# A change to a kernel

A Trainium2 kernel in raw Bass. Each change is traced through the code before it is run; then its result is given, and at the end why.

## The inputs

The reference program's inputs, by name, type and shape:

~~~text
x: float32 [1, 1024, 128]
cond_1024: float32 [1, 128]
ctx_1024: float32 [1, 6404, 128]
L0_xcond_q_mu: float32 [1, 1, 128]
L0_xcond_q_logsig: float32 [1, 1, 128]
L0_xcond_lnkv_g: float32 [128]
L0_xcond_lnkv_b: float32 [128]
L0_xcond_lnq_g: float32 [128]
L0_xcond_lnq_b: float32 [128]
L0_xcond_lnm_g: float32 [128]
L0_xcond_lnm_b: float32 [128]
L0_xcond_lnp_g: float32 [128]
L0_xcond_lnp_b: float32 [128]
L0_xcond_wk: float32 [128, 128]
L0_xcond_bk: float32 [128]
L0_xcond_wv: float32 [128, 128]
L0_xcond_bv: float32 [128]
L0_xcond_wq: float32 [128, 128]
L0_xcond_bq: float32 [128]
L0_xcond_wu: float32 [128, 128]
L0_xcond_bu: float32 [128]
L0_xcond_w1: float32 [128, 128]
L0_xcond_b1: float32 [128]
L0_xcond_w2: float32 [128, 128]
L0_xcond_b2: float32 [128]
L0_ffn_ln1_w: float32 [128]
L0_ffn_ln1_b: float32 [128]
L0_ffn_q_w: float32 [128, 128]
L0_ffn_q_b: float32 [128]
L0_ffn_k_w: float32 [128, 128]
L0_ffn_k_b: float32 [128]
L0_ffn_v_w: float32 [128, 128]
L0_ffn_v_b: float32 [128]
L0_ffn_o_w: float32 [128, 128]
L0_ffn_o_b: float32 [128]
L0_ffn_ln2_w: float32 [128]
L0_ffn_ln2_b: float32 [128]
L0_ffn_router_w: float32 [128, 16]
L0_ffn_fc1_w: float32 [16, 128, 512]
L0_ffn_fc1_b: float32 [16, 512]
L0_ffn_fc2_w: float32 [16, 512, 128]
L0_ffn_fc2_b: float32 [16, 128]
L1_xcond_ln1_w: float32 [128]
L1_xcond_ln1_b: float32 [128]
L1_xcond_ln2_w: float32 [128]
L1_xcond_ln2_b: float32 [128]
L1_xcond_Wq: float32 [1024, 128]
L1_xcond_Wkv: float32 [2048, 128]
L1_xcond_Wo: float32 [128, 1024]
L1_ffn_rW1: float32 [128, 256]
L1_ffn_rb1: float32 [256]
L1_ffn_rW2: float32 [256, 4]
L1_ffn_rb2: float32 [4]
L1_ffn_We1: float32 [4, 128, 512]
L1_ffn_be1: float32 [4, 512]
L1_ffn_We2: float32 [4, 512, 128]
L1_ffn_be2: float32 [4, 128]
~~~

## The kernel

This version passes the check below. Parts that the changes do not touch are left out, as marked.

~~~python
import concourse.bass as bass
from concourse import mybir
from contextlib import ExitStack
F32 = mybir.dt.float32
F32R = mybir.dt.float32r
BF16 = mybir.dt.bfloat16
U32 = mybir.dt.uint32
ALU = mybir.AluOpType
ACT = mybir.ActivationFunctionType
AX = mybir.AxisListType.X
ds = bass.ds
P = 128
# ... lines 13 to 16 left out
CT = CTX // P
# ... lines 18 to 51 left out
SQUARE = ["L0_xcond_wk", "L0_xcond_wv", "L0_xcond_wq", "L0_xcond_wu", "L0_xcond_w1", "L0_xcond_w2",
# ... lines 53 to 55 left out
        self.sem, self.total = sem, 0
# ... lines 57 to 65 left out
        self.ps = ctx.enter_context(nc.psum_tensor("banks", [P, 8, 512], F32))
# ... lines 67 to 82 left out
def load_constants(k, A, before):
    loaded, made = k.sig("constants_loaded"), k.sig("constants_made")
    with k.nc.Block() as block:
# ... lines 86 to 93 left out
        def _(pool):
            pool.memset(k.ident[:], 0.0).then_inc(made.sem, 1)
            pool.memset(k.ones[:], 1.0).then_inc(made.sem, 1)
            pool.memset(k.half[:], -0.5).then_inc(made.sem, 1)
            pool.wait_ge(made.sem, made.at(3))
            pool.affine_select(out=k.ident[:], in_=k.ident[:], compare_op=ALU.not_equal, fill=1.0, base=0,
                               pattern=[[-1, P]], channel_multiplier=1).then_inc(made.sem, 1)
            pool.wait_ge(made.sem, made.at(4))
    loaded.total += 64
    made.total += 4
# ... lines 104 to 130 left out
def transpose_rows(k, src, dst, gain=None, shift=None):
    turned, kept = k.sig("turned"), k.sig("turned_kept")
    with k.nc.Block() as block:
# ... lines 134 to 146 left out
        def _(act):
# ... lines 148 to 150 left out
            else:
                act.activation(dst[:, 512:1024], k.ps[:, 1, :], ACT.Identity, bias=shift,
                               scale=gain).then_inc(kept.sem, 1)
# ... lines 154 to 184 left out
def split_columns(k, v, bank, bias, scale, whole, high, low):
    keep(k, v, v.tensor_scalar(whole, bank, bias, scale, ALU.add, ALU.mult))
    keep(k, v, v.tensor_copy(high, whole))
    keep(k, v, v.tensor_tensor(low, whole, high.bitcast(F32), ALU.subtract))
# ... lines 189 to 196 left out
def normalise_context(k, pieces):
    VECTOR = 1
    varied, rooted, shifted, normed = (k.sig("context_" + name) for name in ("varied", "rooted", "shifted", "normed"))
    loaded = [k.sig(f"context_loaded_{n}") for n in range(len(pieces))]
    constants = k.sig("constants_loaded")
    with k.nc.Block() as block:
# ... lines 203 to 206 left out
        def _(v):
            def shift(n):
                piece, parts, a, tiles = pieces[n]
                v.wait_ge(rooted.sem, rooted.at(n + 1))
                v.scalar_tensor_tensor(out=k.shift[0:parts, a:a + tiles], in0=k.moments[0:parts, a:a + tiles, 0],
                                       scalar=-1.0, in1=k.stat[0:parts, 2, a:a + tiles], op0=ALU.mult,
                                       op1=ALU.mult).then_inc(shifted.sem, 1)
# ... lines 214 to 238 left out
        def _(act):
            for n, (piece, parts, a, tiles) in enumerate(pieces):
                act.wait_ge(shifted.sem, shifted.at(n + 1))
                for t in range(VECTOR if tiles > VECTOR else 0, tiles):
                    last = act.activation(piece[:, t, :], piece[:, t, :], ACT.Identity,
                                          bias=k.shift[0:parts, a + t:a + t + 1],
                                          scale=k.stat[0:parts, 2, a + t:a + t + 1])
                last.then_inc(normed.sem, 1)
            act.wait_ge(normed.sem, normed.at(len(pieces)))
    for s in (varied, rooted, shifted, normed):
        s.total += len(pieces)
def slot_keys_values(k, rows, rest, k_high, k_low, values):
# ... lines 251 to 256 left out
    with ExitStack() as ctx:
# ... lines 258 to 264 left out
        with nc.Block() as block:
            def number(i):
# ... lines 267 to 269 left out
            def stage_and_keep(act, i, r, tiles, parts):
                at = REST0 if i is None else i * W
                if not early(i):
                    act.wait_ge(turned_s.sem, turned_s.at(-1) + number(i))
# ... lines 274 to 276 left out
                act.wait_ge(turned_s.sem, turned_s.at(1) + number(i))
                act.activation(k.zT[:, ds(at, width(tiles, parts))], turned[:, 0:width(tiles, parts)],
                               ACT.Copy).then_inc(kept_s.sem, 1)
            def keep_high(act, i, r, tiles, parts):
                act.wait_ge(keys_s.sem, keys_s.at(1) + number(i))
# ... lines 282 to 286 left out
            def first(i):
                return isinstance(i, int) and i == 0
            def turn(pe, i, r, tiles, parts):
                pe.wait_ge(staged_s.sem, staged_s.at(1) + number(i))
                if not first(i):
                    pe.wait_ge(kept_s.sem, kept_s.at(0) + number(i))
                    pe.wait_ge(input_s.sem, input_s.at(0) + number(i))
# ... lines 294 to 297 left out
            def project(pe, i, r, tiles, parts):
                pe.wait_ge(input_s.sem, input_s.at(1) + number(i))
                if not first(i):
                    pe.wait_ge(high_s.sem, high_s.at(0) + number(i))
                    pe.wait_ge(low_s.sem, low_s.at(0) + number(i))
# ... lines 303 to 305 left out
                if not first(i):
                    pe.wait_ge(stored_s.sem, stored_s.at(0) + number(i))
# ... lines 308 to 311 left out
            def take_input(v, i, r, tiles, parts):
                v.wait_ge(kept_s.sem, kept_s.at(1) + number(i))
                if not early(i):
                    v.wait_ge(values_s.sem, values_s.at(-1) + number(i))
# ... lines 316 to 318 left out
            def keep_low_and_values(v, i, r, tiles, parts):
                v.wait_ge(high_s.sem, high_s.at(1) + number(i))
                to = CT * P if i is None else i * W
                high = k_high[:, ds(to, width(tiles, parts))]
                v.scalar_tensor_tensor(out=k_low[:, ds(to, width(tiles, parts))], in0=keys[:, 0:width(tiles, parts)],
                                       scalar=k.col("L0_xcond_bk"), in1=high.bitcast(F32), op0=ALU.add,
                                       op1=ALU.subtract).then_inc(low_s.sem, 1)
                v.wait_ge(values_s.sem, values_s.at(1) + number(i))
# ... lines 327 to 347 left out
            def _(pe):
                steps(pe, turn, project)
# ... lines 350 to 372 left out
def slot_scores_and_updates(k, k_high, k_low, values, q_high, q_low, total, meanwhile):
# ... lines 374 to 378 left out
    with ExitStack() as ctx:
# ... lines 380 to 384 left out
        update = k.ps[:, 4:6, :]
# ... lines 386 to 397 left out
        with nc.Block() as block:
# ... lines 399 to 425 left out
            def _(pe):
# ... lines 427 to 436 left out
                def add(i, r, parts):
                    first, final = isinstance(i, int) and i == 0, isinstance(i, int) and i == CT
                    pe.wait_ge(scaled_s.sem, scaled_s.at(1) + i)
                    pe.wait_ge(probs_s.sem, probs_s.at(1) + i)
                    for c in range(2):
                        last = pe.matmul(update[:, c, :], value[0:parts, r, :], probs[0:parts, r, c * 512:(c + 1) * 512],
                                         start=first, stop=final)
# ... lines 444 to 484 left out
            def _(act):
                def step(i, r, parts):
# ... lines 487 to 490 left out
                    act.activation(probs[0:parts, r, :], scores[r][0:parts].rearrange("p b c -> p (b c)"), ACT.Exp,
                                   bias=small[0:parts, r, 1:2], scale=SLOT_SCALE,
# ... lines 493 to 537 left out
def slot_attention(k, A, whole=True):
    with ExitStack() as ctx:
# ... lines 540 to 563 left out
        with k.nc.Block() as block:
            @block.scalar
            def _(act):
                act.activation(sigma[:], k.row("L0_xcond_q_logsig"), ACT.Exp).then_inc(exp_s.sem, 1)
# ... lines 568 to 609 left out
def causal_parts(k, xaT, spare, context, queries_by_row, keys_by_row, values, zeros, mask, peaks, sent):
    nc = k.nc
    S = {name: k.sig("parts_" + name) for name in ("cleared", "laid", "projected", "whole", "high", "low", "zeroed")}
    scale = 0
    with nc.Block() as block:
        @block.gpsimd
        def _(pool):
            pool.memset(queries_by_row[:].bitcast(F32), 0.0).then_inc(S["cleared"].sem, 1)
            pool.memset(keys_by_row[:].bitcast(F32), 0.0).then_inc(S["cleared"].sem, 1)
            pool.memset(values[:], 0.0).then_inc(S["cleared"].sem, 1)
            pool.memset(mask[:], 0.0).then_inc(S["cleared"].sem, 1)
            pool.memset(peaks[:], NEG).then_inc(S["cleared"].sem, 1)
            pool.memset(zeros[:], 0.0).then_inc(S["zeroed"].sem, 1)
            pool.wait_ge(S["cleared"].sem, S["cleared"].at(5))
            pool.memset(keys_by_row[:, :, :, ONE:ONE + 1].bitcast(F32), 1.0).then_inc(S["laid"].sem, 1)
            pool.memset(values[:, :, :, HD0:HD0 + 1], 1.0).then_inc(S["laid"].sem, 1)
            pool.affine_select(out=mask[:], in_=mask[:], compare_op=ALU.is_ge, fill=NEG, base=0, pattern=[[-1, P]],
# ... lines 627 to 634 left out
        first = SQUARE.index("L0_ffn_q_w")
        assert SQUARE[first:first + 3] == ["L0_ffn_q_w", "L0_ffn_k_w", "L0_ffn_v_w"]
# ... lines 637 to 640 left out
        def _(pe):
            for t in range(TT):
                pe.matmul(k.ps[:, t, 0:3 * D], xaT[:, t * P:(t + 1) * P],
                          k.squares[:, first:first + 3, :].rearrange("p n d -> p (n d)"), start=True,
                          stop=True).then_inc(S["projected"].sem, 1)
        @block.vector
        def _(v):
            v.wait_ge(S["laid"].sem, S["laid"].at(3))
            for n, half in enumerate(halves):
# ... lines 650 to 654 left out
                v.tensor_tensor(values[:, half, :, 0:HD0], by_head(k.ps[:, half, 2 * D:3 * D]),
                                by_head(k.row("L0_ffn_v_b").unsqueeze(1).to_broadcast([P, 4, D])),
                                ALU.add).then_inc(S["low"].sem, 1)
                for m, (whole, rows, high, low) in enumerate(((context, queries_by_row, HIGH, MIXED),
                                                              (spare, keys_by_row, HIGH, OTHER))):
                    v.wait_ge(S["high"].sem, S["high"].at(2 * n + m + 1))
                    v.tensor_tensor(rows[:, half, :, low:low + HD0], by_head(whole[:, half, :]),
                                    rows[:, half, :, high:high + HD0].bitcast(F32),
                                    ALU.subtract).then_inc(S["low"].sem, 1)
            v.wait_ge(S["low"].sem, S["low"].at(6))
        @block.scalar
        def _(act):
            act.wait_ge(S["laid"].sem, S["laid"].at(3))
            for n, half in enumerate(halves):
                for m, (whole, rows, other) in enumerate(((context, queries_by_row, OTHER),
# ... lines 670 to 673 left out
                    act.activation(flat(rows[:, half, :, other:other + HD0]), source,
                                   ACT.Copy).then_inc(S["high"].sem, 1)
    for name, n in (("cleared", 5), ("laid", 3), ("projected", TT), ("whole", 4), ("high", 4), ("low", 6),
                    ("zeroed", 1)):
        S[name].total += n
def causal_order():
# ... lines 680 to 682 left out
    order = [("queries", 0), ("keys", 0)] + [("fill", 0) + f for f in fills] + [("shift", 0)]
    for g in range(NG):
        ahead = [("queries", g + 1), ("keys", g + 1)] + [("fill", g + 1) + f for f in fills] if g + 1 < NG else []
# ... lines 686 to 704 left out
def causal_attention(k, xaT, spare, context, sent):
    nc = k.nc
    with ExitStack() as ctx:
# ... lines 708 to 721 left out
        S = {name: k.sig("causal_" + name) for name in (
            "made", "taken_vector", "taken_scalar", "piece", "peaked", "negated", "selected", "added", "kept",
# ... lines 724 to 728 left out
        place = {unit: n for n, unit in enumerate(units)}
        by_vector = [unit for unit in units if unit[0] in ("fill", "back")]
        by_scalar = [unit for unit in units if unit[0] not in ("fill", "back")]
# ... lines 732 to 737 left out
        fills_of_group = sum(unit[:2] == ("fill", 0) for unit in units)
        heads = lambda pair: slice(2 * pair, 2 * pair + 2)
        group_columns = lambda g: slice(g * GROUP, (g + 1) * GROUP)
        def wait(engine, name, n):
            if n > 0:
                engine.wait_ge(S[name].sem, n)
        def slot(unit):
            return ring[place[unit] % SLOTS]
        def wait_taken(engine, unit):
            wait(engine, *taken[unit])
        def wait_made(engine, unit):
            wait(engine, "made", place[unit] + 1)
        with nc.Block() as block:
            @block.tensor
            def _(pe):
                def turn(unit, rows):
                    for t in range(TT):
                        last = pe.transpose(slot(unit)[:, t // 4, t % 4 * P:(t % 4 + 1) * P], rows(t), k.ident[:])
                    last.then_inc(S["made"].sem, 1)
                def fill(unit, g, t, a, b, pair):
                    for n in range(2):
                        h = slice(PART * (2 * pair + n), PART * (2 * pair + n) + USED)
                        last = pe.matmul(slot(unit)[:, n, 0:b - a], queries[g % 2][h, t * P:(t + 1) * P],
                                         keys[g % 2][h, a:b], start=True, stop=True)
                    last.then_inc(S["made"].sem, 1)
                def score(unit, g, j, a, b, pair):
                    for n in range(2):
                        h = slice(PART * (2 * pair + n), PART * (2 * pair + n) + USED)
                        last = pe.matmul(slot(unit)[:, n, 0:b - a], keys[g % 2][h, j * P:(j + 1) * P],
                                         queries[g % 2][h, j * P + a:j * P + b], start=True, stop=True)
                    last.then_inc(S["made"].sem, 1)
# ... lines 769 to 780 left out
                for unit in order:
                    kind, g = unit[:2]
                    if kind == "keep":
                        continue
                    if kind == "add":
                        add(*unit[1:])
                        continue
                    if place[unit] >= SLOTS:
                        wait_taken(pe, units[place[unit] - SLOTS])
                    if kind == "queries":
                        turn(unit, lambda t: queries_by_row[:, t, group_columns(g), :].bitcast(F32)
                             .rearrange("p h c -> p (h c)"))
                    elif kind == "keys":
                        turn(unit, lambda t: keys_by_row[:, t, group_columns(g), :].bitcast(F32)
                             .rearrange("p h c -> p (h c)"))
                    elif kind == "fill":
                        wait_taken(pe, ("keys", g))
                        fill(unit, *unit[1:])
                    elif kind == "shift":
                        wait(pe, "negated", g + 1)
                        turn(unit, lambda t: queries_by_row[:, t, group_columns(g), :].bitcast(F32)
# ... lines 802 to 805 left out
                    elif kind == "back":
                        wait(pe, "kept", g + 1)
                        turn(unit, lambda t: out_sb[:, t * P:(t + 1) * P])
            @block.vector
            def _(v):
                def fill(unit, g, t, a, b, pair):
# ... lines 812 to 814 left out
                    if whole:
                        last = v.reduce_max(peaks[:, t, heads(pair), a // 512], slot(unit)[:, :, 0:whole], axis=AX)
                    if diagonal:
                        turn = 2 * t + pair
                        if turn >= 4:
                            wait(v, *taken["fill", g, t - 2, (t - 2) // 4 * 512, (t - 1) * P, pair])
                        for n in range(2):
                            last = v.tensor_tensor_reduce(
                                out=masked[:, 2 * (turn % 4) + n, :], in0=slot(unit)[:, n, whole:whole + P], in1=mask[:], scale=1.0,
# ... lines 824 to 826 left out
                def negate(g):
                    wait(v, *taken[by_vector[[n for n, u in enumerate(by_vector) if u[:2] == ("fill", g)][-1]]])
                    v.reduce_max(peak[:], peaks[:], axis=AX).then_inc(S["peaked"].sem, 1)
                    wait(v, "peaked", g + 1)
                    v.tensor_scalar(queries_by_row[:, :, group_columns(g), ONE], peak[:], -1.0, None,
                                    ALU.mult).then_inc(S["negated"].sem, 1)
                def back(unit, g):
                    wait_made(v, unit)
                    rows = slot(unit).rearrange("p b (t h c) -> p (b t) h c", t=4, h=GROUP)
# ... lines 836 to 841 left out
                for unit in order:
                    if unit[0] == "fill":
                        fill(unit, *unit[1:])
# ... lines 845 to 850 left out
            def _(act):
                def keep(unit, tile):
                    wait_made(act, unit)
                    act.activation(tile[:].rearrange("p (b c) -> p b c", b=2), slot(unit),
                                   ACT.Copy).then_inc(S["taken_scalar"].sem, 1)
                def exponential(unit, g, j, a, b, pair):
# ... lines 857 to 859 left out
                    act.activation(probs[:, j % 3, heads(pair), a:b], slot(unit)[:, :, 0:b - a], ACT.Exp,
                                   scale=float(HD0) ** -0.5).then_inc(S["taken_scalar"].sem, 1)
# ... lines 862 to 874 left out
            def _(pool):
                for g in range(NG):
                    for j in range(TT):
                        wait(pool, "taken_scalar", first_score[g, j])
                        diagonal = probs[:, j % 3, :, 0:P]
                        pool.affine_select(out=diagonal, in_=diagonal, compare_op=ALU.is_ge, fill=0.0, base=0,
                                           pattern=[[0, GROUP], [1, P]],
                                           channel_multiplier=-1).then_inc(S["selected"].sem, 1)
def route(k, xt, xtT, router, weights, scatter, gather):
    nc = k.nc
    with ExitStack() as ctx:
# ... lines 886 to 888 left out
        place = sb("best_place", [P, TT, 8], U32)
# ... lines 890 to 893 left out
        before = sb("chosen_before", [P, TT + 1, 2 * E0])
        location = sb("location", [P, TT, 2 * E0])
        product = sb("route_product", [P, TT, 2 * E0])
        kept = sb("kept", [P, TT, 2])
        slot = sb("slot", [P, TT, 2])
# ... lines 899 to 901 left out
        made, ready = k.sig("route_constants"), k.sig("route_counted")
        exp_s = k.sig("route_exponential")
        with nc.Block() as block:
            @block.gpsimd
            def _(pool):
                pool.iota(expert[:], [[1, E0]], base=0, channel_multiplier=0,
                          allow_small_or_imprecise_dtypes=True).then_inc(made.sem, 1)
                pool.iota(spare[:], [[2 * P, TT], [1, 2]], base=E0 * CAP, channel_multiplier=2,
                          allow_small_or_imprecise_dtypes=True).then_inc(made.sem, 1)
                pool.memset(upper[:], 1.0).then_inc(made.sem, 1)
                pool.wait_ge(made.sem, made.at(3))
                pool.affine_select(out=upper[:], in_=upper[:], compare_op=ALU.is_ge, fill=0.0, base=0,
                                   pattern=[[1, P]], channel_multiplier=-1).then_inc(made.sem, 1)
                pool.wait_ge(made.sem, made.at(4))
# ... lines 916 to 922 left out
            def _(v):
                v.wait_ge(ready.sem, ready.at(TT))
                keep(k, v, v.tensor_copy(logits[:].rearrange("p t e -> p (t e)"), k.ps[:, 0, 0:TT * E0]))
                for t in range(TT):
                    keep(k, v, v.max(best[:, t, :], logits[:, t, :]))
                    keep(k, v, v.max_index(place[:, t, :], best[:, t, :], logits[:, t, :]))
                keep(k, v, v.tensor_copy(placef[:], place[:, :, 0:2]))
                keep(k, v, v.tensor_tensor(probs[:], logits[:], best[:, :, 0:1].to_broadcast([P, TT, E0]),
                                           ALU.subtract))
        made.total += 4
        ready.total += TT
        with nc.Block() as block:
            @block.scalar
            def _(act):
                act.activation(probs[:], probs[:], ACT.Exp).then_inc(exp_s.sem, 1)
# ... lines 938 to 953 left out
        with nc.Block() as block:
# ... lines 955 to 961 left out
            def _(v):
# ... lines 963 to 970 left out
                keep(k, v, v.tensor_tensor(product[:], location[:], chosen[:], ALU.mult))
                keep(k, v, v.reduce_sum(slot[:], both(product), axis=AX))
                keep(k, v, v.reduce_sum(kept[:], both(chosen), axis=AX))
                for n in range(2):
                    keep(k, v, v.tensor_tensor(product[:, :, n * E0:(n + 1) * E0], probs[:],
                                               chosen[:, :, n * E0:(n + 1) * E0], ALU.mult))
                keep(k, v, v.reduce_sum(weights[:], both(product), axis=AX))
# ... lines 978 to 982 left out
                keep(k, v, v.scalar_tensor_tensor(out=flat(slot), in0=flat(placef), scalar=float(CAP), in1=flat(slot),
                                                  op0=ALU.mult, op1=ALU.add))
                keep(k, v, v.tensor_tensor(slot[:], slot[:], kept[:], ALU.mult))
                keep(k, v, v.tensor_copy(gather[:], slot[:]))
                keep(k, v, v.tensor_scalar(kept[:], kept[:], -1.0, 1.0, ALU.mult, ALU.add))
                keep(k, v, v.tensor_tensor(spare[:], spare[:], kept[:], ALU.mult))
                keep(k, v, v.tensor_tensor(slot[:], slot[:], spare[:], ALU.add))
                keep(k, v, v.tensor_copy(scatter[:], slot[:]))
# ... lines 991 to 995 left out
    S = {name: k.sig("expert_" + name) for name in (
        "sent", "rows", "biases", "bias_scaled", "turned", "input", "up", "gelu", "down", "scaled", "stored", "back")}
# ... lines 998 to 1162 left out
def dense_experts(k, A):
    nc = k.nc
    S = {name: k.sig("dense_" + name) for name in (
        "loaded", "router_up", "router_gelu", "router_down", "up", "gelu", "down", "added", "counted")}
    with ExitStack() as ctx:
# ... lines 1168 to 1179 left out
        place = sb("dense_place", [P, TT, 8], U32)
# ... lines 1181 to 1201 left out
        with nc.Block() as block:
# ... lines 1203 to 1222 left out
            def _(v):
# ... lines 1224 to 1229 left out
                for t in range(TT):
                    keep(k, v, v.max(best[:, t, :], logits[:, t, :]))
                    keep(k, v, v.max_index(place[:, t, :], best[:, t, :], logits[:, t, :]))
                keep(k, v, v.tensor_copy(placef[:], place[:, :, 0:2]))
# ... lines 1234 to 1239 left out
        with nc.Block() as block:
            @block.scalar
            def _(act):
                act.activation(probs[:], probs[:], ACT.Exp).then_inc(S["counted"].sem, 1)
# ... lines 1244 to 1309 left out
                        v.scalar_tensor_tensor(out=k.x[:, t, :],
                                               in0=k.ps[:, 4 + 2 * (e % 2) + t // 4, t % 4 * P:(t % 4 + 1) * P],
                                               scalar=probs[:, t, e:e + 1], in1=k.x[:, t, :], op0=ALU.mult,
                                               op1=ALU.add).then_inc(S["added"].sem, 1)
def latents_turned(k):
    with ExitStack() as ctx:
        normed = k.sb("latents_normed", [P, TT, D], ctx=ctx)
        layernorm_rows(k, k.x[:], normed[:])
        layernorm_rows(k, normed[:], normed[:])
        transpose_rows(k, normed, k.zT[:, LAT0:REST0], k.col("L1_xcond_ln2_w"), k.col("L1_xcond_ln2_b"))
    with k.nc.Block() as block:
        @block.vector
        def _(v):
            modulation, lat = k.stat[:, 0, 0:1], k.zT[:, LAT0:REST0]
            keep(k, v, v.tensor_scalar(modulation, k.col("cond_1024"), 1.0, None, ALU.add))
            keep(k, v, v.tensor_scalar(lat, lat, modulation, k.col("cond_1024"), ALU.mult, ALU.add))
            for part in (k.zT[:, 0:LAT0], k.zT[:, REST0:KEYS]):
                keep(k, v, v.tensor_scalar(part, part, k.col("L1_xcond_ln1_w"), k.col("L1_xcond_ln1_b"),
                                           ALU.mult, ALU.add))
PAIRS = H1 // 2
BLOCK = 4 * P
BLOCKS = -(-KEYS // BLOCK)
TILES = KEYS // P
STEPS1 = TILES // 2
RING1 = BLOCKS + 3
assert TILES % 2 == 0 and STEPS1 == 2 * (BLOCKS - 1) + 1 and KEYS - TILES * P == REST
CHUNKS = 8
# ... lines 1337 to 1343 stand in the diff
        lanes[head].insert(place[head], ("fill", head))
    return [turn for both in zip(*lanes) for turn in both]
def perceiver_order():
    order = [("queries", 0), ("queries", 1), ("produce", 0, 0, None, None)]
    for b in range(BLOCKS):
        if b + 1 < BLOCKS:
            order.append(("produce", 0, b + 1, None, None))
        else:
            order.append(("produce", 1, 0, 0, 0))
        order += [("fill", 0, b, t) for t in range(TT)]
    order += [("peak", 0), ("shift", 0)]
    for g in range(PAIRS):
        more, most = g + 1 < PAIRS, g + 2 < PAIRS
        ahead = [("fill", g + 1, b, t) for b in range(BLOCKS) for t in range(TT)] if more else []
        for s in range(STEPS1 + 1):
            tiles = (2 * s, 2 * s + 1) if s < STEPS1 else (TILES,)
            parts = [(i, c) for i in tiles for c in range(2)]
            for i, c in parts:
                order.append(("scores", g, i, c, ahead.pop(0) if ahead and s < STEPS1 else None))
            if ahead and s in FIFTH:
                order.append(ahead.pop(0))
            if s % 2 == 1 and s < 2 * (BLOCKS - 2):
                order.append(("produce", g + 1 if more else None, s // 2 + (1 if s < EXTRA else 2), g, s // 2 + 1))
            elif s == EXTRA and more:
                order.append(("produce", g + 1, s // 2 + 1, None, None))
            elif s == 2 * (BLOCKS - 2) + 1:
                order.append(("produce", None, None, g, BLOCKS - 1))
            elif s == STEPS1 and more:
                order += [("peak", g + 1), ("shift", g + 1)]
                if most:
                    order.append(("queries", g + 2))
                order.append(("produce", g + 2 if most else None, 0, g + 1, 0))
            if s == 0:
                if g:
                    order += [("denominators", g - 1), ("add", g - 1, TILES), ("evacuate", g - 1)]
            else:
                order += [("add", g, 2 * s - 2), ("add", g, 2 * s - 1)]
            order += [("sum", g, i, c) for i, c in parts]
            if 1 <= s <= CHUNKS and g:
                order.append(("invert", g - 1, s - 1))
            if s == CHUNKS and g:
                order.append(("scale", g - 1))
            if s == CHUNKS + 2 and g:
                order.append(("output", g - 1))
        assert not ahead
    g = PAIRS - 1
    order += [("denominators", g), ("add", g, TILES), ("evacuate", g)]
    order += [("invert", g, n) for n in range(CHUNKS)] + [("scale", g), ("output", g)]
    return order
# ... lines 1393 to 1399 stand in the diff
    entries = [e for e in order if e[0] in ringed]
    place = {e: n for n, e in enumerate(entries)}
    number = {}
    for kind in ("queries", "scores", "shift", "denominators", "output", "add", "peak", "evacuate", "invert", "scale"):
        number.update({e: n + 1 for n, e in enumerate([e for e in order if e[0] == kind])})
    highs = {e: n + 1 for n, e in enumerate([e for e in order if e[0] == "produce" and e[1] is not None])}
    made_values = {e: n + 1 for n, e in enumerate([e for e in order if e[0] == "produce" and e[3] is not None])}
    keys_of = {e[1:3]: n for e, n in highs.items()}
    values_of = {e[3:5]: n for e, n in made_values.items()}
    fills = []
    for e in order:
        if e[0] == "fill":
            fills.append(e)
        elif e[0] == "scores" and e[4] is not None:
            fills.append(e[4])
    fill_number = {e: n for n, e in enumerate(fills)}
    by_pool = lambda i, c: c == 1
    sums = [e for e in order if e[0] == "sum"]
    sum_number = {e[1:]: n + 1 for n, e in enumerate([e for e in sums if not by_pool(*e[2:])])}
# ... lines 1419 to 1425 stand in the diff
        k_low = k.sb("pair_k_low", [P, RING1, BLOCK], F32R, ctx=ctx)
        values = k.sb("pair_values", [P, 2, 4, P], ctx=ctx)
        q_high = [k.sb("pair_q_high", [P, TOKENS], F32R, ctx=ctx) for _ in range(2)]
        q_low = [k.sb("pair_q_low", [P, TOKENS], F32R, ctx=ctx) for _ in range(2)]
        q_shift = [k.sb("pair_q_shift", [P, TOKENS], F32R, ctx=ctx) for _ in range(2)]
        one_rows = k.sb("pair_one_rows", [P, P], F32R, ctx=ctx)
        probs = k.sb("pair_probs", [P, 2, 2, 2, 2, 512], ctx=ctx)
        total = k.sb("pair_total", [P, 2, 512], ctx=ctx)
        pooled = k.sb("pair_total_pool", [P, 3, 512], ctx=ctx)
        raw = k.sb("pair_output", [P, TOKENS], ctx=ctx)
        inverse = k.sb("pair_inverse", [P, TOKENS], ctx=ctx)
        peaks = k.sb("pair_peaks", [P, 2, TT, BLOCKS], ctx=ctx)
        peak = k.sb("pair_peak_columns", [P, P + TT], ctx=ctx)
        wq = k.sb("pair_wq", [P, 2, P], ctx=ctx)
        wk = k.sb("pair_wk", [P, 2, P], ctx=ctx)
        wv = k.sb("pair_wv", [P, 2, P], ctx=ctx)
        wo = k.sb("pair_wo", [P, 2, P], ctx=ctx)
        ring = [k.ps[:, 2 * n:2 * n + 2, :] for n in range(2)]
        out = k.ps[:, 4:6, :]
        latents = k.zT[:, LAT0:REST0]
        heads = (slice(0, HD1), slice(HD1, P))
        def wait(engine, name, n):
            if n > 0:
                engine.wait_ge(S[name].sem, n)
        def slot(e):
            return ring[place[e] % 2]
        def wait_made(engine, e):
            wait(engine, "made", place[e] + 1)
# ... lines 1454 to 1466 left out
        def probs_of(i):
            s = i // 2
            return probs[:, s % 2, i % 2]
# ... lines 1470 to 1476 left out
        with nc.Block() as block:
            @block.vector
            def _(v):
                v.memset(one_rows[:].bitcast(F32), 0.0).then_inc(S["cleared"].sem, 1)
                v.memset(peak[:], 0.0).then_inc(S["cleared"].sem, 1)
                wait(v, "cleared", 2)
                for row in (0, HD1):
                    v.memset(one_rows[row:row + 1].bitcast(F32), 1.0).then_inc(S["cleared"].sem, 1)
                wait(v, "cleared", 4)
        with nc.Block() as block:
            @block.sync
            def _(sp):
                def load_first(g):
                    for tile, name, n, cols in ((wq, "wq", 2 * g, heads[0]), (wq, "wq", 2 * g + 1, heads[1]),
                                                (wk, "wk", g, slice(0, P)), (wv, "wv", g, slice(0, P))):
                        sp.dma_start(tile[:, g % 2, cols], A[name][n, :, cols]).then_inc(S[("weights_even", "weights_odd")[g % 2]].sem, 16)
                def load_last(g):
                    for n, head in enumerate(heads):
                        sp.dma_start(wo[head, g % 2, :], A["wo"][2 * g + n, head, :]).then_inc(S[("wo_even", "wo_odd")[g % 2]].sem, 16)
                for g in range(2):
                    load_first(g)
                    load_last(g)
                for g in range(2, PAIRS):
                    wait_made(sp, [e for e in made_values if e[3:5] == (g - 2, BLOCKS - 1)][0])
                    load_first(g)
                    wait_made(sp, ("output", g - 2))
                    load_last(g)
# ... lines 1504 to 1510 stand in the diff
                    old = entries[n]
                    if old[0] == "queries":
                        wait(pe, "qlow", number[old])
                    elif old[0] == "produce":
                        if old in highs:
                            wait(pe, "low", highs[old])
# ... lines 1517 to 1523 stand in the diff
                        wait(pe, "denominated", number[old])
                    elif old[0] == "output":
                        wait(pe, "joined", number[old])
                def queries(e, g):
                    wait_free(e)
                    wait(pe, ("weights_even", "weights_odd")[g % 2], LOADS * (g // 2 + 1))
                    for c in range(2):
                        last = pe.matmul(slot(e)[:, c, :], wq[:, g % 2, :], latents[:, c * 512:(c + 1) * 512],
                                         start=True, stop=True)
                    last.then_inc(S["made"].sem, 1)
                def produce(e, kg, kb, vg, vb):
                    wait_free(e)
                    if kg is not None:
                        wait(pe, ("weights_even", "weights_odd")[kg % 2], LOADS * (kg // 2 + 1))
                        last = pe.matmul(slot(e)[:, 0, 0:width(kb)], wk[:, kg % 2, :],
                                         k.zT[:, kb * BLOCK:kb * BLOCK + width(kb)], start=True, stop=True)
                    if vg is not None:
                        wait(pe, ("weights_even", "weights_odd")[vg % 2], LOADS * (vg // 2 + 1))
                        for t in range(-(-width(vb) // P)):
                            a, n = vb * BLOCK + t * P, min(P, width(vb) - t * P)
                            last = pe.matmul(slot(e)[0:n, 1, t * P:(t + 1) * P], k.zT[:, a:a + n], wv[:, vg % 2, :],
                                             start=True, stop=True)
                    last.then_inc(S["made"].sem, 1)
                def fill(f, head):
                    g, b, t = f[1:]
                    if head == 0:
                        wait(pe, "qhigh", number["queries", g])
                        wait(pe, "high", keys_of[g, b])
                    wait(pe, "peaked", 2 * fills_before(f) + (head + 1 if g else 2))
                    pe.matmul(fill_banks(f)[:, head, 0:width(b)], q_high[g % 2][heads[head], t * P:(t + 1) * P],
# ... lines 1554 to 1560 stand in the diff
                    r, columns = key_columns(g, i)
                    if i % 4 == 0 and c == 0:
                        wait(pe, "low", keys_of[g, i // 4])
                    n = parts_of(i)
                    cols = slice(c * 512, (c + 1) * 512)
                    def product(head, m):
                        left = (one_rows[heads[head], 0:n], k_high[heads[head], r, columns],
                                k_low[heads[head], r, columns], k_high[heads[head], r, columns])[m]
                        right = (q_shift, q_high, q_high, q_low)[m][g % 2][heads[head], cols]
                        return pe.matmul(slot(e)[0:n, head, :], left, right, start=m == 0, stop=m == 3)
# ... lines 1571 to 1584 stand in the diff
                    if i % 4 == 0:
                        wait(pe, "valued", values_of[g, i // 4])
                    if i == 0:
                        wait(pe, "evacuated", g)
                        wait(pe, "peaked", 2 * fill_number["fill", 0, BLOCKS - 1, TT - 1] + 2)
                    for c in range(2):
                        for head in range(2):
                            last = pe.matmul(out[heads[head], c, :], values[0:n, (g * BLOCKS + i // 4) % 2, i % 4, heads[head]],
                                             probs_of(i)[0:n, c, head, :], start=i == 0, stop=i == TILES)
                    last.then_inc(S["added"].sem, 1)
                def shift(e, g):
                    wait_free(e)
                    wait(pe, "negated", number["peak", g])
                    for t in range(TT):
                        last = pe.transpose(slot(e)[:, t // 4, t % 4 * P:(t % 4 + 1) * P], peak[:, t:t + P], k.ident[:])
                    last.then_inc(S["made"].sem, 1)
                def denominators(e, g):
                    wait_free(e)
                    wait(pe, "summed", sum_number[g, TILES, 0])
                    wait(pe, "pooled", pool_number[g, TILES, 1])
                    for c, head, sums_ in ((0, 0, (total[:, 0],)), (0, 1, (total[:, 1], pooled[:, 0])),
                                           (1, 0, (pooled[:, 1],)), (1, 1, (pooled[:, 2],))):
                        for n, part in enumerate(sums_):
                            last = pe.matmul(slot(e)[heads[head], c, :], k.ones[:, 0:HD1], part, start=n == 0,
                                             stop=n == len(sums_) - 1)
                    last.then_inc(S["made"].sem, 1)
                def output(e, g):
                    wait_free(e)
                    wait(pe, "scaled", g + 1)
                    wait(pe, ("wo_even", "wo_odd")[g % 2], 2 * 16 * (g // 2 + 1))
                    for t in range(TT):
                        last = pe.matmul(slot(e)[:, t // 4, t % 4 * P:(t % 4 + 1) * P], raw[:, t * P:(t + 1) * P],
                                         wo[:, g % 2, :], start=True, stop=True)
                    last.then_inc(S["made"].sem, 1)
                for e in order:
# ... lines 1620 to 1623 left out
                    elif e[0] == "fill":
                        for head in range(2):
                            fill(e, head)
# ... lines 1627 to 1631 left out
                        shift(e, *e[1:])
                    elif e[0] == "denominators":
                        denominators(e, *e[1:])
                    elif e[0] == "output":
                        output(e, *e[1:])
            @block.scalar
            def _(act):
                flat = lambda tile: tile.rearrange("p (b c) -> p b c", b=2)
                for e in order:
                    if e[0] == "queries":
                        wait_made(act, e)
                        act.activation(flat(q_high[e[1] % 2][:]), slot(e), ACT.Copy).then_inc(S["qhigh"].sem, 1)
                    elif e[0] == "produce":
                        kg, kb, vg, vb = e[1:]
                        wait_made(act, e)
                        if kg is not None:
                            act.activation(k_high[:, (kg * BLOCKS + kb) % RING1, 0:width(kb)], slot(e)[:, 0, 0:width(kb)],
                                           ACT.Copy).then_inc(S["high"].sem, 1)
                        if vg is not None:
                            whole = width(vb) // P
                            to = values[:, (vg * BLOCKS + vb) % 2].rearrange("p t d -> p (t d)")
                            if width(vb) % P:
                                act.activation(to[0:REST, whole * P:(whole + 1) * P],
                                               slot(e)[0:REST, 1, whole * P:(whole + 1) * P], ACT.Copy)
                            act.activation(to[:, 0:whole * P], slot(e)[:, 1, 0:whole * P],
                                           ACT.Copy).then_inc(S["valued"].sem, 1)
# ... lines 1658 to 1664 stand in the diff
                            if c == 0:
# ... lines 1666 to 1673 stand in the diff
                    elif e[0] == "denominators":
                        g = e[1]
                        wait_made(act, e)
                        wait(act, "scaled", g)
                        act.activation(flat(inverse[:]), slot(e), ACT.Copy).then_inc(S["denominated"].sem, 1)
                    elif e[0] == "evacuate":
                        g = e[1]
                        wait(act, "added", number["add", g, TILES])
                        if g:
                            wait_made(act, ("output", g - 1))
                        act.activation(flat(raw[:]), out, ACT.Copy).then_inc(S["evacuated"].sem, 1)
            @block.vector
            def _(v):
                def read_fill(f):
                    g, b, t = f[1:]
                    if g == 0:
                        wait(v, "filled", 2 * fill_number[f] + 2)
                        v.reduce_max(peaks[:, :, t, b], fill_banks(f)[:, :, 0:width(b)],
                                     axis=AX).then_inc(S["peaked"].sem, 2)
                        return
                    for head in range(2):
                        wait(v, "filled", 2 * fill_number[f] + head + 1)
                        if head == 0 and b == 0 and t == 0:
                            wait(v, "largest", g)
                        v.reduce_max(peaks[:, head, t, b:b + 1], fill_banks(f)[:, head, 0:width(b)],
                                     axis=AX).then_inc(S["peaked"].sem, 1)
                for e in order:
                    if e[0] == "queries":
                        g = e[1]
                        wait(v, "qhigh", number[e])
                        v.tensor_tensor(q_low[g % 2][:].rearrange("p (b c) -> p b c", b=2), slot(e),
                                        q_high[g % 2][:].rearrange("p (b c) -> p b c", b=2).bitcast(F32),
                                        ALU.subtract).then_inc(S["qlow"].sem, 1)
                    elif e[0] == "produce":
                        kg, kb = e[1:3]
                        if kg is not None:
                            wait(v, "high", highs[e])
                            r = (kg * BLOCKS + kb) % RING1
                            v.tensor_tensor(k_low[:, r, 0:width(kb)], slot(e)[:, 0, 0:width(kb)],
                                            k_high[:, r, 0:width(kb)].bitcast(F32), ALU.subtract).then_inc(S["low"].sem, 1)
                    elif e[0] == "fill":
# ... lines 1715 to 1718 left out
                    elif e[0] == "peak":
                        g = e[1]
                        wait(v, "peaked", 2 * fill_number["fill", g, BLOCKS - 1, TT - 1] + 2)
                        if g:
                            wait(v, "shifted", number["shift", g - 1])
# ... lines 1724 to 1728 left out
                    elif e[0] == "sum" and not by_pool(*e[2:]):
                        g, i, c = e[1:]
                        n = parts_of(i)
                        wait(v, "expd", scored(g, i, c))
# ... lines 1733 to 1735 left out
                        if i == 0:
                            if g and c == 0:
                                wait_made(v, ("denominators", g - 1))
                            v.tensor_copy(total[:], probs_of(i)[:, c]).then_inc(S["summed"].sem, 1)
                        else:
# ... lines 1741 to 1743 left out
                            v.tensor_tensor(total[0:n, both], total[0:n, both], probs_of(i)[0:n, c, both],
# ... lines 1745 to 1750 left out
                    elif e[0] == "output":
                        wait_made(v, e)
                        if e[1]:
                            wait(v, "joined", number[e] - 1)
                        v.tensor_tensor(rows[:].rearrange("p t d -> p (t d)").rearrange("p (b c) -> p b c", b=2),
                                        rows[:].rearrange("p t d -> p (t d)").rearrange("p (b c) -> p b c", b=2),
                                        slot(e), ALU.add).then_inc(S["joined"].sem, 1)
                wait(v, "joined", PAIRS)
            @block.gpsimd
            def _(pool):
                for e in order:
                    if e[0] == "sum" and by_pool(*e[2:]):
                        g, i, c = e[1:]
                        wait(pool, "expd", scored(g, i, c))
                        wait(pool, "summed", sum_number[g, last_sum(g, i), 0])
                        n, rows_ = pool_number[g, i, c], parts_of(i)
                        if i == 0:
                            if g:
                                wait_made(pool, ("denominators", g - 1))
                            pool.tensor_copy(pooled[:, 1:3], probs_of(i)[:, c]).then_inc(S["pooled"].sem, 1)
                        elif i == 1:
                            pool.tensor_copy(pooled[:, 0], probs_of(i)[:, 0, 1]).then_inc(S["pooled"].sem, 1)
                            wait(pool, "pooled", n - 2)
                            pool.tensor_tensor(pooled[:, 1:3], pooled[:, 1:3], probs_of(i)[:, c],
                                               ALU.add).then_inc(S["pooled"].sem, 1)
                        else:
                            first = 0 if i % 2 else 1
                            wait(pool, "pooled", n - 1)
                            pool.tensor_tensor(pooled[0:rows_, first:3], pooled[0:rows_, first:3],
                                               probs_of(i)[0:rows_].rearrange("p c h n -> p (c h) n")[:, first + 1:4],
                                               ALU.add).then_inc(S["pooled"].sem, 1)
                    elif e[0] == "scale":
# ... lines 1783 to 1786 left out
def build(nc, A, out, stages=(1, 2, 3, 4)):
    with ExitStack() as ctx:
# ... lines 1789 to 1799 left out
        with ExitStack() as first:
            k.rows = k.sb("row_parameters", [P, len(ROWS), D], ctx=first)
            k.squares = k.sb("square_weights", [P, len(SQUARE), D], ctx=first)
# ... lines 1803 to 1856 left out
~~~

## The check

Each version is built for the chip and then run in the instruction-level simulator with its race detector on. The run must end, and the outputs must be finite and agree with the reference within bounds. A version can fail by a data race, a semaphore race, a deadlock, NaN or inf, wrong values, a read of memory that it has not written, or a refusal by the build. The simulator fills memory that was never written with NaN and refuses most reads of bytes that still belong to an earlier tile.

## Change 1, to the kernel above

~~~diff
--- before.py
+++ after.py
@@ -1337,7 +1337,7 @@
 FIFTH = (16, 18, 20, 22)
 EXTRA = 12
 assert STEPS1 * 4 + len(FIFTH) == BLOCKS * TT
-PLACES = ((0, 0), (0, 3), (0, 3), (1, 4))
+PLACES = ((0, 0), (1, 3), (1, 3), (1, 4))
 def turns_of(place):
     lanes = [[(head, m) for m in range(4)] for head in range(2)]
     for head in range(2):
@@ -1393,7 +1393,7 @@
 def perceiver_attention(k, A, rows):
     nc = k.nc
     S = {name: k.sig("pair_" + name) for name in (
-        "cleared", "weights_even", "weights_odd", "wo_even", "wo_odd", "made", "expd", "high", "low", "valued", "qhigh", "qlow", "shifted", "filled", "peaked",
+        "cleared", "first", "weights_even", "weights_odd", "wo_even", "wo_odd", "made", "expd", "high", "low", "valued", "qhigh", "qlow", "shifted", "filled", "peaked",
         "largest", "negated", "added", "summed", "pooled", "denominated", "inverted", "evacuated", "scaled", "joined")}
     order = perceiver_order()
     ringed = ("queries", "produce", "scores", "shift", "denominators", "output")
@@ -1419,7 +1419,7 @@
     pool_number = {e[1:]: n + 1 + (e[1] + 1 if e[2] else e[1])
                    for n, e in enumerate([e for e in sums if by_pool(*e[2:])])}
     def scored(g, i, c):
-        return next_scores[g, i, c]
+        return 2 * next_scores[g, i, c]
     next_scores = {e[1:4]: number[e] for e in entries if e[0] == "scores"}
     with ExitStack() as ctx:
         k_high = k.sb("pair_k_high", [P, RING1, BLOCK], F32R, ctx=ctx)
@@ -1504,7 +1504,7 @@
             @block.tensor
             def _(pe):
                 LOADS = 4 * 16
-                def wait_free(e):
+                def wait_free(e, head=1):
                     n = place[e] - 2
                     if n < 0:
                         return
@@ -1517,7 +1517,7 @@
                         if old in made_values:
                             wait(pe, "valued", made_values[old])
                     elif old[0] == "scores":
-                        wait(pe, "expd", number[old])
+                        wait(pe, "expd", 2 * number[old] - (1 if head == 0 else 0))
                     elif old[0] == "shift":
                         wait(pe, "shifted", number[old])
                     elif old[0] == "denominators":
@@ -1554,7 +1554,6 @@
                               k_high[heads[head], (g * BLOCKS + b) % RING1, 0:width(b)], start=True,
                               stop=True).then_inc(S["filled"].sem, 1)
                 def scores(e, g, i, c, f):
-                    wait_free(e)
                     if i == 0 and c == 0:
                         wait(pe, "qlow", number["queries", g])
                         wait(pe, "shifted", number["shift", g])
@@ -1571,14 +1570,15 @@
                     turns = [(head, m) for m in range(4) for head in range(2)]
                     if f is not None:
                         turns = turns_of(PLACES[i % 2 * 2 + c])
-                    final = [turn for turn in turns if turn[0] != "fill"][-1]
                     for turn in turns:
                         if turn[0] == "fill":
                             fill(f, turn[1])
-                        elif turn == final:
-                            product(*turn).then_inc(S["made"].sem, 1)
-                        else:
-                            product(*turn)
+                            continue
+                        if turn[1] == 0:
+                            wait_free(e, turn[0])
+                        last = product(*turn)
+                        if turn[1] == 3:
+                            last.then_inc(S[("first", "made")[turn[0]]].sem, 1)
                 def add(e, g, i):
                     n = parts_of(i)
                     wait(pe, "expd", scored(g, i, 1))
@@ -1658,7 +1658,6 @@
                     elif e[0] == "scores":
                         g, i, c = e[1:4]
                         n = parts_of(i)
-                        wait_made(act, e)
                         old = before_last_step(g, i)
                         if old is not None:
                             wait(act, "added", number[("add",) + old])
@@ -1666,8 +1665,10 @@
                                 wait(act, "summed", sum_number[old + (0,)])
                             if c == 1 or old[1] % 2:
                                 wait(act, "pooled", pool_number[old + (1,)])
-                        act.activation(probs_of(i)[0:n, c], slot(e)[0:n], ACT.Exp,
-                                       scale=1.0 / 8.0).then_inc(S["expd"].sem, 1)
+                        for head in range(2):
+                            wait(act, ("first", "made")[head], (number[e], place[e] + 1)[head])
+                            act.activation(probs_of(i)[0:n, c, head], slot(e)[0:n, head], ACT.Exp,
+                                           scale=1.0 / 8.0).then_inc(S["expd"].sem, 1)
                     elif e[0] == "shift":
                         wait_made(act, e)
                         act.activation(flat(q_shift[e[1] % 2][:]), slot(e), ACT.Copy).then_inc(S["shifted"].sem, 1)
~~~

### Trace

1. The hunks in order.
- `PLACES`: the head-0 fill moves from index 0 to 1 of its lane in entries 1 and 2. It touches PE order and `fill_banks`.
- New semaphore `first`.
- `scored` doubles, for the `expd` waits of `add` and of both sums.
- `wait_free` gains `head=1`.
- The `scores` branch of `wait_free` waits `2 * number[old]`, less 1 for head 0.
- `wait_free(e)` leaves the top of `scores`.
- The turn loop calls `wait_free` before each `m == 0` product. The `m == 3` product increments `first` (head 0) or `made` (head 1).
- ACT loses `wait_made(act, e)`.
- One Exp becomes two, each with its own wait and `expd` increment. Ring banks 0 to 3 and `probs` are touched.

2. Turn orders. `turns_of` inserts the fill in each lane, then interleaves the lanes.
- No fill: (0,0) (1,0) (0,1) (1,1) (0,2) (1,2) (0,3) (1,3).
- Place (0,0): F0 F1 (0,0) (1,0) ... (0,3) (1,3).
- Place (1,3): lane 0 is (0,0) F0 (0,1) (0,2) (0,3), lane 1 is (1,0) (1,1) (1,2) F1 (1,3). Interleaved: (0,0) (1,0) F0 (1,1) (0,1) (1,2) (0,2) F1 (0,3) (1,3).
- Place (1,4): (0,0) (1,0) F0 (1,1) (0,1) (1,2) (0,2) (1,3) (0,3) F1.

In the last order (1,3) is issued before (0,3). F0 precedes F1 in all orders, so the `filled` count 2n+1, 2n+2 still means head 0, then head 1.

3. Counts. Each scores entry increments `made` once, at (1,3), so `place[e] + 1` keeps its meaning. It increments `first` once, at (0,3), and ACT waits `number[e]`, the rank among scores entries: 1 for (0,0,0), 2 for (0,0,1). `expd` goes 2N−1 after head 0 and 2N after head 1 of entry N, both from ACT, whose queue the Trainium skill's page "PSUM — Partial Sum Buffer" gives as strict FIFO. The largest value: `STEPS1 == 2 * (BLOCKS - 1) + 1` and `STEPS1 * 4 + 4 == BLOCKS * TT` with TT = 8 give 8·BLOCKS on both sides for any BLOCKS, so these two do not give the total. The Trainium skill does not say what the largest semaphore value is. One more semaphore is small against the 256 on the core, of which some are reserved.

4. Under place (1,4), does `made` firing before (0,3) mislead a waiter? ACT's head-0 Exp waits on `first`, which rides on (0,3) itself. The head-1 Exp waits on `made`, which rides on (1,3), the last write of bank `head = 1`. Other printed `wait_made` calls name produce, output, denominators or queries entries, whose increments come from later matmuls. Each Exp therefore waits on the last writer of its own bank.

5. Does an Exp meet PE in one bank? `slot(e)[0:n, head]` is bank 2r+head of ring slot r. The head-0 Exp reads bank 2r while PE may still write (1,3) to bank 2r+1. These are different banks, which the same skill page reports as clean. The head-1 Exp starts after the head-0 Exp, and PE has by then finished both banks of that slot. The operand is one 512-column fp32 bank into `probs_of(i)[0:n, c, head]`, shape [n, 512] on both sides: legal.

6. Reuse of a slot. Entry at place p reuses the slot of place p−2.
- Old entry is scores N. Product (0,0) waits `expd >= 2N−1`, the finished head-0 read of bank 2r, and writes only bank 2r. Product (1,0) waits `expd >= 2N` and writes bank 2r+1. Example: old N = 1, waits 1 and 2.
- While (0,0) writes bank 2r, ACT may read bank 2r+1: different banks again.
- Old entry of another kind: the branch ignores `head`, and (0,0) waits for the whole slot.
- New entry of another kind: `wait_free(e)` with `head=1` waits 2N, both reads done.

Every write into a ring bank follows its last reader.

7. The two heads are different row tiles (partitions 0:64 and 64:128). They write different banks within one entry. Across entries, a bank keeps its head for scores. Accumulation: `start=m == 0` still opens each bank, m rises in order within a lane, and fills write `fill_banks`, so no group clears another's bits.

8. What goes with the removed `wait_free(e)` at the top? For place (0,0) the fills F0, F1 now issue before any `wait_free`. Suspicion: the fill writes a bank that only that wait protected. `fill_banks` is not printed. The ring holds banks 0 to 3 and `out` banks 4 and 5, and the printed `add` wait on `peaked` at `i == 0` concerns only pair 0. A fill inside scores has g ≥ 1 and cannot share the slot being written. Its reader is DVE's `reduce_max`, and the guard is `wait(pe, "peaked", 2 * fills_before(f) + (head + 1 if g else 2))`, unchanged. Its inputs are guarded by the `qhigh` and `high` waits under `head == 0`, and F1 follows F0.

9. Did those fills or the early products lean on `expd` for their inputs? `q_shift`, `q_low` and `k_low` have their own waits (`shifted`, `qlow`, `low`) at the top of `scores`, still present. For later overwrites of PE's inputs: ACT rewrites `k_high`, `q_high`, `q_shift` after `wait_made` of a later entry, whose increment is on a later matmul. The page "TensorE: Matmul & The Clock Gate" states that matmuls end in program order, so earlier products and fills have read their operands. The moved F0 stays inside its entry.

10. `probs`. The head-0 Exp follows the waits on `added`, `summed`, `pooled`, which stand before the loop and cover both heads. Readers: `add` waits `scored(g, i, 1)` = 2N, which includes all four Exps of tile i. DVE waits `scored(g, i, 0)`, both heads of c = 0. Pool waits `scored(g, i, 1)`, which also covers its read of `[:, 0, 1]`. The two Exps write disjoint parts of `probs`, so no wait is needed between them. Lines 1733 to 1735 and 1741 to 1743 are left out; the printed users of `expd` all go through `scored` or `wait_free`.

11. Deadlock? Each PE wait in `scores` is the same as before or later in PE order or weaker. ACT's waits for entry N need (0,3) and (1,3) of N. These need `expd` of entry at p−2 (earlier in ACT's order) and `peaked` for F0, F1 placed before them. F1 in places (0,0) and (1,3) precedes (1,3) as before; F0 moves later by two products, still ahead of (0,3). DVE's `read_fill` waits on `filled`, and F0 now needs `expd >= 2N` of the entry two places back. That Exp needs `summed` only from the step before last, which DVE reaches before this fill's read. No cycle forms.

12. Semaphore races? `first` is incremented by PE alone and `expd` by ACT alone, so each value has one source. `made` at (1,3) remains PE-only and in order.

13. Weighing. No fault was found. The riskiest new access is product (0,0) writing bank 2r while ACT still reads bank 2r+1 of the old entry. It is closed by `wait(pe, "expd", 2 * number[old] - (1 if head == 0 else 0))` together with the per-head banks. The arithmetic is unchanged. The version is expected to pass.

Verdict before the run: it passes the check (chance of passing: 85 in 100).

### Result

The version passed the check. It also gave the right result on a Trainium2 chip.

## Why change 1 passed

A near version failed with a data race:

~~~text
PsumBankConflict: PSUM bank conflict (core 0): DVE READ(banks) and the earlier PE WRITE(banks) both use PSUM bank 6, partitions 0-31, and nothing orders them: the earlier instruction is PE instruction #2661 and engine DVE is only synchronized with PE instructions through #2660.
Prior Instruction I-7416 :  PE Matmult wait:S[pair_peaked]>=239 out=[dt.float32@banks_set+3072:[[4096, 128], [1, 512]]] in=[dt.float32r@pair_k_high_89_set+7680:[[9216, 64], [1, 512]], dt.float32r@pair_q_high_93_set:[[1024, 64], [1, 128]]] start_tensor_calc=True stop_tensor_calc=True tile_size=(64, 128) tile_position=(0, 0)  update:S[pair_filled]++1
[cut]
~~~

From that version to this one:

~~~diff
--- before.py
+++ after.py
@@ -1338,5 +1338,5 @@
 EXTRA = 12
 assert STEPS1 * 4 + len(FIFTH) == BLOCKS * TT
-PLACES = ((1, 0), (3, 0), (3, 1), (4, 2))
+PLACES = ((0, 0), (1, 3), (1, 3), (1, 4))
 def turns_of(place):
     lanes = [[(head, m) for m in range(4)] for head in range(2)]
~~~

The version holds because every entry of `PLACES` issues the head-0 fill before the head-1 fill. The rule comes from the code. Both fills increment `filled`, and `read_fill` waits `2 * fill_number[f] + head + 1`, so the odd count must come from head 0. `turns_of` interleaves lane 0 first, so a head-0 place no larger than the head-1 place suffices. (0, 0), (1, 3), (1, 3) and (1, 4) all meet this.

The near version's (1, 0) issues product (0,0), then the head-1 fill, then the head-0 fill. The message shows #2661 writing bank 6 (offset 3072 = 6·512) at `tile_position=(0, 0)`, which is the head-0 fill. The pitch 9216 gives RING1 = 18 and BLOCKS = 15, and offset 7680 is ring row 15. That row alone also fits g = 2, b = 3. The wait `pair_peaked >= 239` and the `q_high` operand at offset 0 single out g = 1, b = 0, t = 0, which has 15·8 = 120 fills before it. It is the fill of the first scores entry, which takes place (1, 0). DVE is synchronized only through #2660. In this order the head-1 fill is the matmul issued just before the head-0 fill. Its increment brought `filled` to 2·120 + 1 = 241 and met DVE's head-0 wait, so `reduce_max` read bank 6 unordered with its writer. The Trainium skill's page "PSUM — Partial Sum Buffer" states that such an overlap raises an error and that the colliding reader mostly gets wrong data; no chip run of the near version is shown.

The ring slots are kept safe per bank by `wait(pe, "expd", 2 * number[old] - (1 if head == 0 else 0))`, and each Exp waits on its bank's last product.

The trace in hindsight. Step 2 decided it: its three interleavings recount correctly, and "F0 precedes F1 in all orders" closes the near version's race. Step 13 ranked the ring-bank reuse as riskiest and did not return to this.

Step 4 is incomplete. "name produce, output, denominators or queries entries" omits `shift`, which ACT also waits on with `wait_made`; its increment rides on a later transpose, so the conclusion stands.

Step 11 is wrong where it says that F0 "now needs" `expd` of the entry two places back. The removed `wait_free(e)` already imposed that wait, and under place (0, 0) F0 no longer follows it. No dependency is added, so the conclusion stands.

Step 8 inferred the left-out `fill_banks`; the message places that head-0 fill in bank 6, outside the ring. Step 11 rested on the left-out `before_last_step`, and step 3 on an unprinted TT = 8. The right result on a chip settles step 3's doubt about the doubled `expd` values at this size.

To carry over. When a change moves instructions that increment one shared semaphore, and a reader takes consecutive counts to mean particular instructions, write out each issue order. Check that every count comes from the writer of the bank that is read, or from a later matmul.
